# A change to a kernel

A Trainium2 kernel in Tile. Each change is traced through the code before it is run; then its result is given, and at the end why.

## The inputs

From the reference program:

~~~python
kernel_name = 'mk_hybrid_d2_jaxref_r8_9a4760'
~~~

The reference program's inputs, by name, type and shape:

~~~text
L0_attn_a_x: float32 [2, 512, 512]
L0_attn_a_Wq_d: float32 [512, 12]
L0_attn_a_bq_d: float32 [12]
L0_attn_a_W_qk: float32 [12, 128]
L0_attn_a_b_qk: float32 [128]
L0_attn_a_Wkv_d: float32 [512, 4]
L0_attn_a_bkv_d: float32 [4]
L0_attn_a_Wv_u: float32 [4, 512]
L0_attn_a_bv_u: float32 [512]
L0_attn_a_Wo: float32 [512, 512]
L0_attn_a_bo: float32 [512]
L0_attn_b_Wq: float32 [4096, 512]
L0_attn_b_Wkr: float32 [512, 512]
L0_attn_b_Wdk: float32 [512, 512]
L0_attn_b_Wupk: float32 [512, 512]
L0_attn_b_Wupv: float32 [1024, 512]
L0_attn_b_Wo: float32 [512, 4096]
L0_ffn_weight: float32 [512, 512]
L0_ffn_bias: float32 [512]
L0_ffn_lora_A: float32 [3, 16, 512]
L0_ffn_lora_B: float32 [3, 512, 16]
L0_ffn_lora_start_indices: int32 [4]
L1_attn_a_wq_a: float32 [192, 512]
L1_attn_a_q_norm_w: float32 [192]
L1_attn_a_wq_b: float32 [6144, 192]
L1_attn_a_wkv_a: float32 [128, 512]
L1_attn_a_kv_norm_w: float32 [64]
L1_attn_a_wkv_b: float32 [8192, 64]
L1_attn_a_wo: float32 [512, 4096]
L1_attn_b_qkv_w: float32 [512, 1536]
L1_attn_b_qkv_b: float32 [1536]
L1_attn_b_out_w: float32 [512, 512]
L1_attn_b_out_b: float32 [512]
L1_ffn_W_base: float32 [512, 512]
L1_ffn_b_base: float32 [512]
L1_ffn_W_router: float32 [8, 512]
L1_ffn_A: float32 [8, 16, 512]
L1_ffn_B: float32 [8, 512, 16]
~~~

## The kernel

This version passes the check below.

~~~python
from contextlib import ExitStack
import numpy as np
import concourse.bass as bass
import concourse.tile as tile
from concourse import mybir
from concourse._compat import with_exitstack
from concourse.masks import make_identity
F32 = mybir.dt.float32
I32 = mybir.dt.int32
AF = mybir.ActivationFunctionType
ALU = mybir.AluOpType
AX = mybir.AxisListType
B, S, D = 2, 512, 512
P = 128
NT = S // P
KC = D // P
NTILES = B * NT
H = 32
class Block:
    def __init__(self, ctx, tc, x, out):
        nc = self.nc = tc.nc
        self.tc = tc
        self.out = out
        pool = lambda name, bufs, **kw: ctx.enter_context(tc.tile_pool(name=name, bufs=bufs, **kw))
        self.const = pool("const", 1)
        self.w = pool("w", 2)
        self.work = pool("work", 2)
        self.small = pool("small", 6)
        self.psum = pool("psum", 2, space=bass.MemoryType.PSUM)
        self.x = []
        for t in range(NTILES):
            xt = self.const.tile([P, D], F32, tag=f"x{t}", name=f"x{t}")
            nc.sync.dma_start(out=xt, in_=x[t])
            self.x.append(xt)
        self.xT = [
            self.const.tile([P, KC, S], F32, tag=f"xT{b}", name=f"xT{b}") for b in range(B)
        ]
        self.ident = self.const.tile([P, P], F32, tag="ident", name="ident")
        make_identity(nc, self.ident)
        self.mhalf = self.const.tile([P, 1], F32, tag="mhalf", name="mhalf")
        nc.gpsimd.memset(self.mhalf, -0.5)
        self.masks = {}
        for name, value, width in (("where", -1e30, P), ("add", -66504.0, S)):
            m = self.const.tile([P, width], F32, tag=f"mask_{name}", name=f"mask_{name}")
            nc.gpsimd.memset(m, 0.0)
            nc.gpsimd.affine_select(
                out=m, in_=m, compare_op=ALU.is_ge, fill=value, base=0,
                pattern=[[-1, width]], channel_multiplier=1,
            )
            self.masks[name] = m
    def load(self, src, shape, tag, bufs=None, dtype=F32):
        t = self.w.tile(shape, dtype, tag=tag, name=tag, bufs=bufs)
        self.nc.sync.dma_start(out=t, in_=src)
        return t
    def load_row(self, src, width, tag, parts=P, dtype=F32):
        t = self.w.tile([parts, width], dtype, tag=tag, name=tag, bufs=1)
        self.nc.sync.dma_start(out=t, in_=src.broadcast_to([parts, width]))
        return t
    def bank(self, tag, bufs):
        return self.psum.tile([P, 512], F32, tag=tag, name=tag, bufs=bufs)
    def proj(self):
        return self.bank("pj", 2)
    def tr(self):
        return self.bank("tp", 2)
    def sc(self):
        return self.bank("sc", 3)
    def av(self):
        return self.bank("av", 1)
    def sm(self, width, tag):
        return self.small.tile([P, width], F32, tag=tag, name=tag)
    def chain(self, out, pairs):
        for i, (lhsT, rhs) in enumerate(pairs):
            self.nc.tensor.matmul(out, lhsT, rhs, start=(i == 0), stop=(i == len(pairs) - 1))
    def layernorm(self, t):
        nc = self.nc
        stats = self.sm(6, "ln_stats")
        nc.vector.bn_stats(stats, self.x[t])
        mv = self.sm(2, "ln_mv")
        nc.vector.bn_aggr(mv, stats)
        rstd = self.inv_sqrt(mv[:, 1:2], 1.0, 1e-5)
        xn = self.work.tile([P, D], F32, tag="xn", name="xn")
        nc.vector.tensor_scalar(xn, self.x[t], mv[:, 0:1], rstd, ALU.subtract, ALU.mult)
        tp = self.tr()
        for c in range(KC):
            nc.tensor.transpose(tp[:, bass.ts(c, P)], xn[:, bass.ts(c, P)], self.ident)
        nc.scalar.copy(
            self.xT[t // NT][:, :, bass.ts(t % NT, P)], tp.rearrange("p (c q) -> p c q", c=KC)
        )
    def inv_sqrt(self, v, scale, eps):
        ve = self.sm(1, "ve")
        self.nc.vector.tensor_scalar(ve, v, scale, eps, ALU.mult, ALU.add)
        r = self.sm(1, "rstd")
        self.nc.gpsimd.tensor_tensor(r, ve, self.mhalf, ALU.pow)
        return r
    def layernorm_all(self):
        for t in range(NTILES):
            self.layernorm(t)
    def add_bias(self, bias):
        for t in range(NTILES):
            self.nc.gpsimd.tensor_tensor(self.x[t], self.x[t], bias, ALU.add)
    def add_to_x(self, t, ps):
        self.nc.vector.tensor_tensor(self.x[t], ps, self.x[t], ALU.add)
    def softmax(self, qk, mask):
        nc = self.nc
        probs = self.work.tile([P, NT, S], F32, tag="probs", name="probs")
        for qt in range(NT):
            kv = (qt + 1) * P if mask == "where" else S
            ps = self.sc()
            lhsT, rhs = qk(qt, kv)
            nc.tensor.matmul(ps[:, :kv], lhsT, rhs, start=True, stop=True)
            if mask:
                part = ps[:, qt * P : kv]
                nc.vector.tensor_tensor(part, part, self.masks[mask][:, : kv - qt * P], ALU.add)
            nmax = self.sm(1, "nmax")
            nc.vector.tensor_reduce(nmax, ps[:, :kv], AX.X, ALU.max, negate=True)
            total = self.sm(1, "total")
            row = probs[:, qt, :kv]
            nc.scalar.activation(row, ps[:, :kv], AF.Exp, bias=nmax, scale=1.0, accum_out=total)
            inv = self.sm(1, "inv")
            nc.vector.reciprocal(inv, total)
            nc.gpsimd.tensor_scalar(row, row, inv, 1.0, ALU.mult, ALU.mult)
        return probs
    def attend(self, probs, values, out, causal, first=True, last=True):
        nc = self.nc
        pT = self.work.tile([P, NT, S], F32, tag="pT", name="pT")
        for kc in range(NT):
            q0 = kc if causal else 0
            tp = self.tr()
            for qt in range(q0, NT):
                nc.tensor.transpose(
                    tp[:, bass.ts(qt, P)], probs[:, qt, bass.ts(kc, P)], self.ident
                )
            copy = nc.scalar.copy if kc % 2 else nc.vector.tensor_copy
            copy(pT[:, kc, q0 * P :], tp[:, q0 * P :])
        for kc in range(NT):
            q0 = kc * P if causal else 0
            nc.tensor.matmul(
                out[:, q0:],
                values(kc),
                pT[:, kc, q0:],
                start=(first and kc == 0),
                stop=(last and kc == NT - 1),
            )
    @staticmethod
    def run_units(units):
        prev, hook = None, None
        for front, back, after in units:
            state = front()
            if hook:
                hook()
            hook = None
            if prev:
                prev[0](prev[1])
                hook = prev[2]
            prev = (back, state, after)
        if hook:
            hook()
        prev[0](prev[1])
        if prev[2]:
            prev[2]()
def attn_latent_small(k, a):
    nc, tc = k.nc, k.tc
    with ExitStack() as ctx:
        lp = ctx.enter_context(tc.tile_pool(name="a", bufs=2))
        one = lambda shape, tag: lp.tile(shape, F32, tag=tag, name=tag, bufs=1)
        wqd = k.load(a["a_wqd"], [P, KC, P], "w3", 6)
        wkvd = k.load(a["a_wkvd"], [P, KC, P], "w3", 6)
        wqk = k.load(a["a_wqk"], [P, 2, P], "a_wqk", 1)
        bqd = k.load(a["a_bqd"], [P, 1], "a_bqd", 1)
        bqk = k.load(a["a_bqk"], [P, 8], "a_bqk", 1)
        bkvc = k.load(a["a_bkvc"], [P, 1], "a_bkvc", 1)
        bkvr = k.load_row(a["a_bkvr"], 4, "a_bkvr")
        wvT = k.load(a["a_wvT"], [P, KC, 4], "a_wvT", 1)
        own = k.load(a["c_own"], [P, KC, H], "c_own", 1)
        bvu = k.load(a["a_bvu"], [P, KC], "a_bvu", 1)
        wo = k.load(a["a_wo"], [P, KC, D], "w8", 5)
        bo = k.load_row(a["a_bo"], D, "bias")
        spare = 4
        nm = []
        for i in range(3):
            m = one([P, NT, P], f"nm{i}")
            nc.gpsimd.memset(m, 0.0)
            nm.append(m)
        keys, qs, vals = [], [], []
        def prepare(b):
            for t in range(NT):
                k.layernorm(b * NT + t)
            xT = k.xT[b]
            ps = k.proj()
            k.chain(ps, [(wkvd[:, c], xT[:, c]) for c in range(KC)])
            ck = one([P, S], f"keys{b}")
            nc.vector.tensor_scalar(ck, ps, bkvc, None, ALU.add)
            keys.append(ck)
            ps = k.proj()
            k.chain(ps, [(wqd[:, c], xT[:, c]) for c in range(KC)])
            cq = one([P, S], "raw")
            nc.vector.tensor_scalar(cq, ps, bqd, None, ALU.add)
            q = one([P, 8, S], f"qs{b}")
            for t in range(8):
                g = t % 4
                rows = slice(32 * g, 32 * g + 32)
                ps = k.sc()
                nc.tensor.matmul(ps, wqk[rows, t // 4], cq[rows], start=True, stop=True)
                nc.vector.tensor_scalar(q[:, t], ps, bqk[:, t : t + 1], 0.5, ALU.add, ALU.mult)
            qs.append(q)
            vk = one([P, NT, 4, 32], f"vals{b}")
            nc.gpsimd.memset(vk, 0.0)
            for i in range(4):
                nc.gpsimd.memset(vk[:, :, i, 5 * i + 4 : 5 * i + 5], 1.0)
            ps = k.proj()
            for t in range(NT):
                k.chain(
                    ps[:, 4 * t : 4 * t + 4],
                    [(xT[:, c, bass.ts(t, P)], wkvd[:, c, 0:4]) for c in range(KC)],
                )
            for i in range(4):
                nc.vector.tensor_tensor(
                    vk[:, :, i, 5 * i : 5 * i + 4],
                    ps[:, : 4 * NT].rearrange("p (t d) -> p t d", d=4),
                    bkvr.unsqueeze(1).broadcast_to([P, NT, 4]),
                    ALU.add,
                )
            vals.append(vk)
        for b in range(B):
            prepare(b)
        wv_diag = one([P, KC, H, 4], "wv_diag")
        nc.vector.tensor_tensor(
            wv_diag,
            own.unsqueeze(3).broadcast_to([P, KC, H, 4]),
            wvT.unsqueeze(2).broadcast_to([P, KC, H, 4]),
            ALU.mult,
        )
        ps = k.proj()
        k.chain(ps, [(wv_diag[:, c].rearrange("p h d -> p (h d)"), wo[:, c]) for c in range(KC)])
        folded = one([P, D], "folded")
        nc.vector.tensor_copy(folded, ps)
        bv_rep = one([P, KC, P], "wv_diag")
        nc.vector.tensor_copy(bv_rep, bvu.unsqueeze(2).broadcast_to([P, KC, P]))
        ps = k.proj()
        k.chain(ps, [(bv_rep[:, c], wo[:, c]) for c in range(KC)])
        bias = one([P, D], "bias_all")
        nc.vector.tensor_tensor(bias, ps, bo, ALU.add)
        k.add_bias(bias)
        quartets = [(b, half, i) for b in range(B) for half in range(2) for i in range(4)]
        qm, probs, accs, ctxs = {}, {}, {}, {}
        rows = [slice(32 * g, 32 * g + 32) for g in range(4)]
        def scores(u, qt):
            b, half, i = quartets[u]
            q = qs[b][:, 4 * half + i]
            for g in range(4):
                ps = k.sc()
                nc.tensor.matmul(
                    ps, q[rows[g], bass.ts(qt, P)], keys[b][rows[g]], start=True, stop=True
                )
                at = 32 * g + spare
                nc.vector.tensor_reduce(
                    nm[u % 3][:, qt, at : at + 1], ps, AX.X, ALU.max, negate=True
                )
        def maxima(u):
            b, half, i = quartets[u]
            tp = k.tr()
            for qt in range(NT):
                nc.tensor.transpose(tp[:, bass.ts(qt, P)], nm[u % 3][:, qt], k.ident)
            t = lp.tile([P, S], F32, tag="qm", name="qm")
            nc.vector.tensor_tensor(t, tp, qs[b][:, 4 * half + i], ALU.add)
            qm[u] = t
        def transposed(u, kc):
            b, half, i = quartets[u]
            pt = k.work.tile([P, 4, S], F32, tag=("probs", "pT")[kc % 2], name="pt")
            probs[u, kc] = pt
            for g in range(4):
                ps = k.proj() if g % 2 else k.tr()
                nc.tensor.matmul(
                    ps, keys[b][rows[g], bass.ts(kc, P)], qm[u][rows[g]], start=True, stop=True
                )
                nc.scalar.activation(pt[:, g], ps, AF.Exp)
        def values(u, kc):
            b, half, i = quartets[u]
            if (i, kc) == (0, 0):
                accs[b, half] = k.av()
            acc = accs[b, half]
            pt = probs.pop((u, kc))
            for g in range(4):
                nc.tensor.matmul(
                    acc[rows[g]],
                    vals[b][:, kc, i],
                    pt[:, g],
                    start=((i, kc) == (0, 0)),
                    stop=((i, kc) == (3, NT - 1)),
                )
            if (i, kc) == (3, NT - 1):
                divide(b, half, acc)
        def divide(b, half, acc):
            raw = one([P, S], "raw")
            nc.scalar.copy(raw, acc)
            tp = k.tr()
            for qt in range(NT):
                nc.tensor.transpose(tp[:, bass.ts(qt, P)], raw[:, bass.ts(qt, P)], k.ident)
            part = tp.rearrange("p (n s) -> p n s", s=32)[:, :, 0:20].rearrange(
                "p n (i e) -> p n i e", e=5
            )
            inv = k.small.tile([P, 16, 4], F32, tag="inv_all", name="inv_all")
            nc.vector.reciprocal(inv, part[:, :, :, 4])
            if half == 0:
                ctxs[b] = one([P, 2, 16, 4, 4], "ctx")
            nc.vector.tensor_tensor(
                ctxs[b][:, half],
                part[:, :, :, 0:4],
                inv.unsqueeze(3).broadcast_to([P, 16, 4, 4]),
                ALU.mult,
            )
            if half == 1:
                project(b)
        def project(b):
            view = ctxs[b].rearrange("p e (t g) i d -> p t e (g i d)", g=4)
            flat = one([P, NT, P], "flat")
            nc.gpsimd.tensor_copy(flat.rearrange("p t (e f) -> p t e f", e=2), view)
            tp = k.tr()
            for t in range(NT):
                nc.tensor.transpose(tp[:, bass.ts(t, P)], flat[:, t], k.ident)
            ctxT = one([P, S], "ctxT")
            nc.scalar.copy(ctxT, tp)
            for t in range(NT):
                ps = k.proj()
                nc.tensor.matmul(ps, ctxT[:, bass.ts(t, P)], folded, start=True, stop=True)
                k.add_to_x(b * NT + t, ps)
        n = 4 * len(quartets)
        for s in range(n + 7):
            u, j = divmod(s - 5, 4)
            if j == 0 and 0 <= u < len(quartets):
                maxima(u)
            if s < n:
                scores(*divmod(s, 4))
            if 0 <= s - 6 < n:
                transposed(*divmod(s - 6, 4))
            if 0 <= s - 7 < n:
                values(*divmod(s - 7, 4))
def ffn_lora(k, a):
    nc, tc = k.nc, k.tc
    with ExitStack() as ctx:
        lp = ctx.enter_context(tc.tile_pool(name="f0", bufs=2))
        w = k.load(a["f0_w"], [P, KC, D], "w8", 5)
        la = k.load(a["f0_a"], [P, KC, 48], "w3", 6)
        lb = k.load(a["f0_b"], [48, D], "w3", 6)
        bias = k.load_row(a["f0_bias"], D, "bias")
        starts = k.load_row(a["f0_starts"], 4, "f0_starts", parts=48, dtype=I32)
        rows = k.load(a["c_lora"], [48, 3], "c_lora", 1)
        startf = lp.tile([48, 4], F32, tag="startf", name="startf")
        nc.vector.tensor_copy(startf, starts)
        coef = lp.tile([48, B], F32, tag="coef", name="coef")
        for b in range(B):
            c = lp.tile([48, 4], F32, tag="le", name="le")
            nc.vector.tensor_scalar(c, startf, float(b), None, ALU.is_le)
            r = lp.tile([48, 3], F32, tag="rank", name="rank")
            both = lp.tile([48, 2], F32, tag="both", name="both")
            nc.vector.tensor_tensor(both, c[:, 1:3], c[:, 2:4], ALU.mult)
            nc.vector.tensor_tensor(r[:, 0:2], c[:, 1:3], both, ALU.subtract)
            nc.vector.tensor_copy(r[:, 2:3], both[:, 1:2])
            nc.vector.tensor_tensor(r, r, rows, ALU.mult)
            nc.vector.tensor_reduce(coef[:, b : b + 1], r, AX.X, ALU.add)
        k.layernorm_all()
        k.add_bias(bias)
        for b in range(B):
            xT = k.xT[b]
            ps = k.proj()
            k.chain(ps[:48], [(la[:, c], xT[:, c]) for c in range(KC)])
            h = lp.tile([48, S], F32, tag="h", name="h")
            nc.vector.tensor_scalar(h, ps[:48], coef[:, b : b + 1], None, ALU.mult)
            for t in range(NT):
                cols = bass.ts(t, P)
                ps = k.sc()
                k.chain(ps, [(xT[:, c, cols], w[:, c]) for c in range(KC)] + [(h[:, cols], lb)])
                k.add_to_x(b * NT + t, ps)
def attn_gqa(k, a):
    nc, tc = k.nc, k.tc
    G, J = 8, 4
    with ExitStack() as ctx:
        lp = ctx.enter_context(tc.tile_pool(name="b", bufs=2))
        one = lambda shape, tag: lp.tile(shape, F32, tag=tag, name=tag, bufs=1)
        wdk = k.load(a["b_wdk"], [P, KC, D], "w8", 5)
        tables = {}
        for n in ("cosq", "sinq", "cosk", "sink"):
            tables[n] = one([P, S], n)
            nc.sync.dma_start(out=tables[n], in_=a["c_b_" + n])
        def load(g):
            return dict(
                wq=k.load(a["b_wq"][g], [P, KC, J * P], "w8", 5),
                wo=k.load(a["b_wo"][g], [P, J, D], "w8", 5),
                wkr=k.load(a["b_wkr"][g], [P, KC, P], "w3", 6),
                wupk=k.load(a["b_wupk"][g], [P, KC, P], "w3", 6),
                wupv=k.load(a["b_wupv"][g], [P, KC, P], "w3", 6),
            )
        w = load(0)
        k.layernorm_all()
        ckvT = []
        for b in range(B):
            ck = one([P, KC, S], f"ckvT{b}")
            for m in range(KC):
                ps = k.proj()
                k.chain(ps, [(wdk[:, c, bass.ts(m, P)], k.xT[b][:, c]) for c in range(KC)])
                nc.scalar.copy(ck[:, m], ps)
            ckvT.append(ck)
        def rope(ps, kind, out):
            cos, sin = tables["cos" + kind], tables["sin" + kind]
            t1 = lp.tile([P, S], F32, tag="t1", name="t1")
            t2 = lp.tile([P, S], F32, tag="t2", name="t2")
            nc.vector.tensor_tensor(t1, ps, cos, ALU.mult)
            nc.vector.tensor_tensor(t2[0:64], ps[64:128], sin[64:128], ALU.mult)
            nc.vector.tensor_tensor(t2[64:128], ps[0:64], sin[0:64], ALU.mult)
            nc.gpsimd.tensor_tensor(out, t1, t2, ALU.add)
        def prepare(w):
            kT, v = [], []
            for b in range(B):
                ps = k.proj()
                k.chain(
                    ps,
                    [(w["wkr"][:, c], k.xT[b][:, c]) for c in range(KC)]
                    + [(w["wupk"][:, c], ckvT[b][:, c]) for c in range(KC)],
                )
                kt = lp.tile([P, S], F32, tag=f"kT{b}", name=f"kT{b}")
                rope(ps, "k", kt)
                kT.append(kt)
                ps = k.proj()
                for t in range(NT):
                    k.chain(
                        ps[:, bass.ts(t, P)],
                        [(ckvT[b][:, c, bass.ts(t, P)], w["wupv"][:, c]) for c in range(KC)],
                    )
                vt = lp.tile([P, NT, P], F32, tag=f"v{b}", name=f"v{b}")
                nc.scalar.copy(vt.rearrange("p t d -> p (t d)"), ps)
                v.append(vt)
            return kT, v
        ctxs = {}
        def unit(w, kT, v, g, b, j):
            def front():
                ps = k.proj()
                k.chain(ps, [(w["wq"][:, c, bass.ts(j, P)], k.xT[b][:, c]) for c in range(KC)])
                q = lp.tile([P, S], F32, tag="q", name="q")
                rope(ps, "q", q)
                return k.softmax(lambda qt, kv: (q[:, bass.ts(qt, P)], kT[b][:, :kv]), "where")
            def back(probs):
                if j == 0:
                    ctxs[b] = lp.tile([P, J, S], F32, tag="ctxT", name="ctxT")
                av = k.av()
                k.attend(probs, lambda kc: v[b][:, kc], av, True)
                nc.scalar.copy(ctxs[b][:, j], av)
            def after():
                for t in range(NT):
                    ps = k.proj()
                    k.chain(ps, [(ctxs[b][:, i, bass.ts(t, P)], w["wo"][:, i]) for i in range(J)])
                    k.add_to_x(b * NT + t, ps)
            return front, back, after if j == J - 1 else None
        def units():
            nonlocal w
            for g in range(G):
                now = w
                if g + 1 < G:
                    w = load(g + 1)
                kT, v = prepare(now)
                for b in range(B):
                    for j in range(J):
                        yield unit(now, kT, v, g, b, j)
        k.run_units(units())
def attn_mla(k, a):
    nc, tc = k.nc, k.tc
    G, J = 8, 4
    QL, KL = 192, 64
    scale = float(1.0 / np.sqrt(np.float32(192)))
    with ExitStack() as ctx:
        lp = ctx.enter_context(tc.tile_pool(name="m", bufs=2))
        one = lambda shape, tag: lp.tile(shape, F32, tag=tag, name=tag, bufs=1)
        wa = k.load(a["m_wa"], [P, KC, QL + KL + 64], "w8", 5)
        nw = k.load_row(a["m_nw"], QL + KL, "m_nw")
        cosq, sinq = one([P, S], "cosq"), one([P, S], "sinq")
        nc.sync.dma_start(out=cosq[64:128], in_=a["c_m_cosq"])
        nc.sync.dma_start(out=sinq[64:128], in_=a["c_m_sinq"])
        cosk, sink = one([P, NT, 32], "cosk"), one([P, NT, 32], "sink")
        nc.sync.dma_start(out=cosk, in_=a["c_m_cosk"])
        nc.sync.dma_start(out=sink, in_=a["c_m_sink"])
        def load(g):
            w = dict(
                qn=k.load(a["m_wqn"][g], [P, J, QL], "w3", 6),
                wk=k.load(a["m_wk"][g], [P, J, KL], "w3", 6),
                wv=k.load(a["m_wv"][g], [P, J, KL], "w3", 6),
                wo=k.load(a["m_wo"][g], [P, J, D], "w8", 5),
                q0=lp.tile([P, J, P], F32, tag="q0", name="q0"),
                q1=lp.tile([64, J, P], F32, tag="q1", name="q1"),
            )
            nc.sync.dma_start(out=w["q0"][:, :, 64:128], in_=a["m_wpe0"][g])
            nc.sync.dma_start(out=w["q1"][:, :, 64:128], in_=a["m_wpe1"][g])
            return w
        w = load(0)
        k.layernorm_all()
        lat0 = [one([P, S], f"lat0_{b}") for b in range(B)]
        lat1 = [one([64, S], f"lat1_{b}") for b in range(B)]
        kT = [one([P, S], f"kT{b}") for b in range(B)]
        vals = [one([P, NT, KL], f"vals{b}") for b in range(B)]
        for t in range(NTILES):
            b, tt = divmod(t, NT)
            cols = bass.ts(tt, P)
            ps = k.proj()
            k.chain(ps[:, :320], [(k.xT[b][:, c, cols], wa[:, c]) for c in range(KC)])
            y = lp.tile([P, 320], F32, tag="y", name="y")
            for lo, hi in ((0, QL), (QL, QL + KL)):
                junk = lp.tile([P, QL], F32, tag="junk", name="junk")
                ss = k.sm(1, "ss")
                nc.scalar.activation(junk[:, : hi - lo], ps[:, lo:hi], AF.Square, accum_out=ss)
                r = k.inv_sqrt(ss, 1.0 / (hi - lo), 1e-6)
                nc.vector.scalar_tensor_tensor(
                    y[:, lo:hi], ps[:, lo:hi], r, nw[:, lo:hi], ALU.mult, ALU.mult
                )
            nc.vector.tensor_copy(vals[b][:, tt], y[:, QL : QL + KL])
            x1, x2 = ps[:, 256:288], ps[:, 288:320]
            co, si = cosk[:, tt], sink[:, tt]
            t1 = lp.tile([P, 4, 32], F32, tag="kr", name="kr")
            nc.vector.tensor_tensor(t1[:, 0], x1, co, ALU.mult)
            nc.vector.tensor_tensor(t1[:, 1], x2, si, ALU.mult)
            nc.vector.tensor_tensor(t1[:, 2], x1, si, ALU.mult)
            nc.vector.tensor_tensor(t1[:, 3], x2, co, ALU.mult)
            nc.vector.tensor_tensor(y[:, 256:288], t1[:, 0], t1[:, 1], ALU.subtract)
            nc.vector.tensor_tensor(y[:, 288:320], t1[:, 2], t1[:, 3], ALU.add)
            tp = k.tr()
            nc.tensor.transpose(tp[:, 0:P], y[:, 0:128], k.ident)
            nc.tensor.transpose(tp[:64, P : 2 * P], y[:, 128:192], k.ident)
            nc.tensor.transpose(tp[:, 2 * P : 3 * P], y[:, 192:320], k.ident)
            nc.scalar.copy(lat0[b][:, cols], tp[:, 0:P])
            nc.scalar.copy(lat1[b][:, cols], tp[:64, P : 2 * P])
            nc.scalar.copy(kT[b][:, cols], tp[:, 2 * P : 3 * P])
        def prepare(w):
            ps = k.proj()
            for j in range(J):
                nc.tensor.matmul(
                    ps[:, bass.ts(j, KL)], w["qn"][:, j, 0:P], w["wk"][:, j], start=True, stop=True
                )
            nc.vector.tensor_copy(
                w["q0"][:, :, 0:KL], ps[:, : J * KL].rearrange("p (j c) -> p j c", j=J)
            )
            ps = k.proj()
            for j in range(J):
                nc.tensor.matmul(
                    ps[:64, bass.ts(j, KL)], w["qn"][:, j, P:QL], w["wk"][:, j], start=True, stop=True
                )
            nc.vector.tensor_copy(
                w["q1"][:, :, 0:KL], ps[:64, : J * KL].rearrange("p (j c) -> p j c", j=J)
            )
            m = lp.tile([P, J // 2, D], F32, tag="fold", name="fold")
            for pair in range(J // 2):
                ps = k.proj()
                for e in range(2):
                    j = 2 * pair + e
                    nc.tensor.matmul(
                        ps[64 * e : 64 * e + 64], w["wv"][:, j], w["wo"][:, j], start=True, stop=True
                    )
                nc.scalar.copy(m[:, pair], ps)
            return m
        accs, ctxs = {}, {}
        def unit(w, m, b, j):
            pair, e = divmod(j, 2)
            def front():
                ps = k.proj()
                k.chain(ps, [(w["q0"][:, j], lat0[b]), (w["q1"][:, j], lat1[b])])
                q = lp.tile([P, S], F32, tag="q", name="q")
                t1 = lp.tile([P, S], F32, tag="t1", name="t1")
                t2 = lp.tile([P, S], F32, tag="t2", name="t2")
                nc.scalar.mul(q[0:64], ps[0:64], scale)
                pe = slice(64, 128)
                nc.vector.tensor_tensor(t1[pe], ps[pe], cosq[pe], ALU.mult)
                nc.vector.tensor_tensor(t2[64:96], ps[96:128], sinq[96:128], ALU.mult)
                nc.vector.tensor_tensor(t2[96:128], ps[64:96], sinq[64:96], ALU.mult)
                nc.gpsimd.tensor_tensor(q[pe], t1[pe], t2[pe], ALU.add)
                return k.softmax(lambda qt, kv: (q[:, bass.ts(qt, P)], kT[b][:, :kv]), "where")
            def back(probs):
                if j == 0:
                    ctxs[b] = lp.tile([P, J // 2, S], F32, tag="ctxT", name="ctxT")
                if e == 0:
                    accs[b] = k.av()
                k.attend(
                    probs, lambda kc: vals[b][:, kc], accs[b][64 * e : 64 * e + 64], True
                )
                if e == 1:
                    nc.scalar.copy(ctxs[b][:, pair], accs[b])
            def after():
                for t in range(NT):
                    ps = k.proj()
                    k.chain(ps, [(ctxs[b][:, i, bass.ts(t, P)], m[:, i]) for i in range(J // 2)])
                    k.add_to_x(b * NT + t, ps)
            return front, back, after if j == J - 1 else None
        def units():
            nonlocal w
            for g in range(G):
                now = w
                if g + 1 < G:
                    w = load(g + 1)
                m = prepare(now)
                for b in range(B):
                    for j in range(J):
                        yield unit(now, m, b, j)
        k.run_units(units())
def ffn_moe(k, a, last=False):
    nc, tc = k.nc, k.tc
    E, R = 8, 16
    with ExitStack() as ctx:
        lp = ctx.enter_context(tc.tile_pool(name="f1", bufs=3))
        w = k.load(a["f1_w"], [P, KC, D], "w8", 5)
        war = k.load(a["f1_ar"], [P, KC, E * R + E], "w3", 6)
        wb = k.load(a["f1_b"], [P, D], "w3", 6)
        bias = k.load_row(a["f1_bias"], D, "bias")
        order = k.load_row(a["c_order"], E, "c_order")
        k.layernorm_all()
        k.add_bias(bias)
        def best(p, name):
            top = k.sm(1, name)
            nc.vector.tensor_reduce(top, p, AX.X, ALU.max)
            cand = lp.tile([P, E], F32, tag="cand", name="cand")
            nc.vector.scalar_tensor_tensor(cand, p, top, order, ALU.is_equal, ALU.mult)
            first = k.sm(1, "first")
            nc.vector.tensor_reduce(first, cand, AX.X, ALU.max)
            hot = lp.tile([P, E], F32, tag="hot" + name, name="hot" + name)
            nc.vector.tensor_scalar(hot, cand, first, None, ALU.is_equal)
            return top, hot
        def front(t):
            b, cols = t // NT, bass.ts(t % NT, P)
            ps = k.proj()
            k.chain(ps[:, : E * R + E], [(k.xT[b][:, c, cols], war[:, c]) for c in range(KC)])
            logits = ps[:, E * R : E * R + E]
            nmax = k.sm(1, "nmax")
            nc.vector.tensor_reduce(nmax, logits, AX.X, ALU.max, negate=True)
            p = lp.tile([P, E], F32, tag="p", name="p")
            nc.scalar.activation(p, logits, AF.Exp, bias=nmax, scale=1.0)
            p1, hot1 = best(p, "p1")
            rest = lp.tile([P, E], F32, tag="rest", name="rest")
            nc.vector.scalar_tensor_tensor(rest, hot1, -2.0, p, ALU.mult, ALU.add)
            p2, hot2 = best(rest, "p2")
            both = k.sm(1, "both")
            nc.vector.tensor_tensor(both, p1, p2, ALU.add)
            inv = k.sm(1, "inv")
            nc.vector.reciprocal(inv, both)
            c1 = lp.tile([P, E], F32, tag="c1", name="c1")
            nc.vector.tensor_scalar(c1, hot1, p1, None, ALU.mult)
            c2 = lp.tile([P, E], F32, tag="c2", name="c2")
            nc.vector.scalar_tensor_tensor(c2, hot2, p2, c1, ALU.mult, ALU.add)
            comb = lp.tile([P, E], F32, tag="comb", name="comb")
            nc.vector.tensor_scalar(comb, c2, inv, 2.0, ALU.mult, ALU.mult)
            hw = lp.tile([P, E, R], F32, tag="hw", name="hw")
            nc.vector.tensor_tensor(
                hw,
                ps[:, : E * R].rearrange("p (e r) -> p e r", e=E),
                comb.unsqueeze(2).broadcast_to([P, E, R]),
                ALU.mult,
            )
            return hw
        def back(t, hw):
            b, cols = t // NT, bass.ts(t % NT, P)
            tp = k.tr()
            nc.tensor.transpose(tp[:, :P], hw.rearrange("p e r -> p (e r)"), k.ident)
            hT = lp.tile([P, P], F32, tag="hT", name="hT")
            nc.scalar.copy(hT, tp[:, :P])
            ps = k.sc()
            k.chain(ps, [(k.xT[b][:, c, cols], w[:, c]) for c in range(KC)] + [(hT, wb)])
            k.add_to_x(t, ps)
            if last:
                nc.sync.dma_start(out=k.out[t], in_=k.x[t])
        prev = None
        for t in range(NTILES):
            hw = front(t)
            if prev is not None:
                back(*prev)
            prev = (t, hw)
        back(*prev)
def attn_mha(k, a):
    nc, tc = k.nc, k.tc
    T = 4
    scale = 0.25
    with ExitStack() as ctx:
        lp = ctx.enter_context(tc.tile_pool(name="h", bufs=2))
        one = lambda shape, tag: lp.tile(shape, F32, tag=tag, name=tag, bufs=1)
        wq = k.load(a["h_wq"], [P, KC, D], "w8", 5)
        wk = k.load(a["h_wk"], [P, KC, D], "w8", 5)
        wv = k.load(a["h_wv"], [P, KC, D], "w8", 5)
        wo = k.load(a["h_wo"], [P, T, D], "w8", 5)
        bq = k.load(a["h_bq"], [P, T], "h_bq", 1)
        bk = k.load(a["h_bk"], [P, T], "h_bk", 1)
        bv = k.load_row(a["h_bv"], D, "h_bv")
        bo = k.load_row(a["h_bo"], D, "bias")
        turn = k.load(a["c_turn"], [P, P], "w3", 6)
        parity = k.load(a["c_parity"], [P, 2], "c_parity", 1)
        tables = {}
        for n in ("cos", "sin"):
            tables[n] = one([P, S], n)
            nc.sync.dma_start(out=tables[n], in_=a["c_h_" + n])
        k.layernorm_all()
        k.add_bias(bo)
        def rotated(b, w, bias, tt, out):
            ps = k.proj()
            k.chain(ps, [(w[:, c, bass.ts(tt, P)], k.xT[b][:, c]) for c in range(KC)])
            y = lp.tile([P, S], F32, tag="y", name="y")
            nc.scalar.activation(y, ps, AF.Identity, bias=bias[:, tt : tt + 1], scale=1.0)
            ps = k.proj()
            nc.tensor.matmul(ps, turn, y, start=True, stop=True)
            t2 = lp.tile([P, S], F32, tag="t2", name="t2")
            nc.vector.tensor_tensor(t2, ps, tables["sin"], ALU.mult)
            nc.gpsimd.tensor_tensor(out, y, tables["cos"], ALU.mult)
            nc.gpsimd.tensor_tensor(out, out, t2, ALU.add)
        def values(b):
            v = lp.tile([P, NT, H, 32], F32, tag="v", name="v")
            nc.gpsimd.memset(v, 0.0)
            for t in range(NT):
                ps = k.proj()
                k.chain(ps, [(k.xT[b][:, c, bass.ts(t, P)], wv[:, c]) for c in range(KC)])
                for e in range(2):
                    pick = lambda z: z.rearrange("p (n e d) -> p n e d", e=2, d=16)[:, :, e]
                    nc.vector.tensor_tensor(
                        v[:, t].rearrange("p (n e) s -> p n e s", e=2)[:, :, e, 16 * e : 16 * e + 16],
                        pick(ps),
                        pick(bv),
                        ALU.add,
                    )
            return v
        def heads(b, tt):
            q = lp.tile([P, S], F32, tag="q", name="q")
            rotated(b, wq, bq, tt, q)
            kr = lp.tile([P, S], F32, tag="kr", name="kr")
            rotated(b, wk, bk, tt, kr)
            kk = lp.tile([P, 2, S], F32, tag="kk", name="kk")
            for e in range(2):
                nc.gpsimd.tensor_scalar(
                    kk[:, e], kr, parity[:, e : e + 1], scale, ALU.mult, ALU.mult
                )
            return q, kk
        accs, ctxs = {}, {}
        def unit(b, tt, n, q, kk, v):
            g, e = divmod(n, 2)
            rows = slice(32 * g, 32 * g + 32)
            def front():
                return k.softmax(
                    lambda qt, kv: (q[rows, bass.ts(qt, P)], kk[rows, e, :kv]), "add"
                )
            def back(probs):
                if tt == 0 and n == 0:
                    ctxs[b] = one([P, T, S], "ctxT")
                if n == 0:
                    accs[b] = k.av()
                k.attend(
                    probs,
                    lambda kc: v[:, kc, 8 * tt + n],
                    accs[b][rows],
                    False,
                    first=(e == 0),
                    last=(e == 1),
                )
                if n == 7:
                    nc.scalar.copy(ctxs[b][:, tt], accs[b])
            def after():
                for t in range(NT):
                    ps = k.proj()
                    k.chain(ps, [(ctxs[b][:, i, bass.ts(t, P)], wo[:, i]) for i in range(T)])
                    k.add_to_x(b * NT + t, ps)
            return front, back, after if (tt, n) == (T - 1, 7) else None
        def units():
            for b in range(B):
                v = values(b)
                for tt in range(T):
                    q, kk = heads(b, tt)
                    for n in range(8):
                        yield unit(b, tt, n, q, kk, v)
        k.run_units(units())
@with_exitstack
def kernel_body(ctx: ExitStack, tc: tile.TileContext, a: dict, out: bass.AP):
    k = Block(ctx, tc, a["x"], out)
    attn_latent_small(k, a)
    ffn_lora(k, a)
    attn_gqa(k, a)
    ffn_lora(k, a)
    attn_mla(k, a)
    ffn_moe(k, a)
    attn_mha(k, a)
    ffn_moe(k, a, last=True)
def _kmajor(w):
    return w.reshape(-1, P, w.shape[-1]).transpose(1, 0, 2)
def _constants():
    p = np.arange(P)
    f = np.float32
    c = {}
    c["c_own"] = (
        np.arange(H)[None, None, :] == (np.arange(KC)[None, :, None] * 8 + p[:, None, None] // 16)
    ).astype(f)
    c["c_lora"] = (np.arange(48)[:, None] // 16 == np.arange(3)).astype(f)
    c["c_order"] = (8.0 - np.arange(8, dtype=f))[None, :]
    c["c_parity"] = ((p[:, None] // 16) % 2 == np.arange(2)).astype(f)
    turn = np.zeros((P, P), f)
    for m in range(P):
        if m % 16 < 8:
            turn[m + 8, m] = -1.0
        else:
            turn[m - 8, m] = 1.0
    c["c_turn"] = turn
    pos = np.arange(S, dtype=f)
    inv = (1.0 / 10000.0 ** (np.arange(0, 128, 2, dtype=f) / f(128))).astype(f)
    ang = np.outer(pos, inv).astype(f)
    cos = np.concatenate([np.cos(ang), np.cos(ang)], -1).T
    sin = np.concatenate([np.sin(ang), -np.sin(ang)], -1).T
    scale = f(1.0) / np.sqrt(f(128))
    rot = (np.arange(64) < 32)[:, None]
    rot = np.concatenate([rot, rot])
    c["c_b_cosq"], c["c_b_sinq"] = cos * scale, sin * scale
    c["c_b_cosk"], c["c_b_sink"] = np.where(rot, cos, f(1)), np.where(rot, sin, f(0))
    inv = (1.0 / 10000.0 ** (np.arange(0, 64, 2, dtype=f) / f(64))).astype(f)
    ang = np.outer(pos, inv).astype(f)
    cos, sin = np.cos(ang), np.sin(ang)
    scale = f(1.0) / np.sqrt(f(192))
    c["c_m_cosq"] = np.concatenate([cos, cos], -1).T * scale
    c["c_m_sinq"] = np.concatenate([sin, -sin], -1).T * scale
    c["c_m_cosk"] = cos.reshape(NT, P, 32).transpose(1, 0, 2)
    c["c_m_sink"] = sin.reshape(NT, P, 32).transpose(1, 0, 2)
    inv = (1.0 / 10000.0 ** (np.arange(0, 8, dtype=f) / f(8))).astype(f)
    ang = np.outer(pos, inv).astype(f)
    cos, sin = np.tile(np.cos(ang), (1, 16)).T, np.tile(np.sin(ang), (1, 16)).T
    c["c_h_cos"], c["c_h_sin"] = cos, sin
    return {n: np.ascontiguousarray(v, dtype=f) for n, v in c.items()}
def _layout(i):
    o = {}
    o["x"] = i["L0_attn_a_x"].reshape(NTILES, P, D)
    wide = lambda w, n: np.pad(w, ((0, 0), (0, 32 - n)))
    wide = lambda w, n: np.pad(w, ((0, 0), (0, 32 - n)))
    wide = lambda w, n: np.pad(w, ((0, 0), (0, 32 - n)))
    o["a_wqd"] = _kmajor(np.tile(wide(i["L0_attn_a_Wq_d"], 12), 4))
    o["a_bqd"] = np.tile(np.pad(i["L0_attn_a_bq_d"], (0, 20)), 4).reshape(P, 1)
    o["a_wkvd"] = _kmajor(np.tile(wide(i["L0_attn_a_Wkv_d"], 4), 4))
    spare = np.zeros(28, np.float32)
    spare[0] = 1.0
    o["a_bkvc"] = np.tile(np.concatenate([i["L0_attn_a_bkv_d"], spare]), 4).reshape(P, 1)
    o["a_bkvr"] = i["L0_attn_a_bkv_d"].reshape(1, 4)
    wqk = i["L0_attn_a_W_qk"].reshape(12, 2, 4, 4, 4).transpose(0, 1, 3, 2, 4)
    wqk = np.pad(wqk, ((0, 20), (0, 0), (0, 0), (0, 0), (0, 28))).reshape(32, 2, 4, P)
    o["a_wqk"] = wqk.transpose(2, 0, 1, 3).reshape(P, 2, P)
    bqk = i["L0_attn_a_b_qk"].reshape(2, 4, 4, 4).transpose(0, 2, 1, 3)
    o["a_bqk"] = np.pad(bqk, ((0, 0), (0, 0), (0, 0), (0, 28))).reshape(8, P).T
    o["a_wvT"] = _kmajor(i["L0_attn_a_Wv_u"].T)
    o["a_bvu"] = i["L0_attn_a_bv_u"].reshape(KC, P).T
    o["a_wo"] = _kmajor(i["L0_attn_a_Wo"])
    o["a_bo"] = i["L0_attn_a_bo"].reshape(1, D)
    o["f0_w"] = _kmajor(i["L0_ffn_weight"].T)
    o["f0_bias"] = i["L0_ffn_bias"].reshape(1, D)
    o["f0_a"] = _kmajor(i["L0_ffn_lora_A"].reshape(48, D).T)
    o["f0_b"] = i["L0_ffn_lora_B"].transpose(0, 2, 1).reshape(48, D)
    o["f0_starts"] = i["L0_ffn_lora_start_indices"].reshape(1, 4)
    heads = lambda w, n: w.reshape(n, w.shape[0] // n, w.shape[1])
    groups = lambda w: w.transpose(0, 2, 1).reshape(8, KC, P, -1).transpose(0, 2, 1, 3)
    o["b_wdk"] = _kmajor(i["L0_attn_b_Wdk"].T)
    o["b_wq"] = groups(heads(i["L0_attn_b_Wq"], 8))
    for name, at, src in (("b_wkr", 0, "L0_attn_b_Wkr"), ("b_wupk", 32, "L0_attn_b_Wupk")):
        w = heads(i[src], 8)
        pad = np.zeros((8, P, D), w.dtype)
        pad[:, at : at + 32] = w[:, :32]
        pad[:, at + 64 : at + 96] = w[:, 32:]
        o[name] = groups(pad)
    o["b_wupv"] = groups(heads(i["L0_attn_b_Wupv"], 8))
    o["b_wo"] = i["L0_attn_b_Wo"].T.reshape(8, 4, P, D).transpose(0, 2, 1, 3)
    deal = lambda w, ax: np.concatenate(
        [w.take(range(0, 64, 2), ax), w.take(range(1, 64, 2), ax)], ax
    )
    wkva = i["L1_attn_a_wkv_a"]
    o["m_wa"] = _kmajor(
        np.concatenate([i["L1_attn_a_wq_a"], wkva[:64], deal(wkva[64:], 0)]).T
    )
    o["m_nw"] = np.concatenate([i["L1_attn_a_q_norm_w"], i["L1_attn_a_kv_norm_w"]]).reshape(1, 256)
    wqb = i["L1_attn_a_wq_b"].reshape(8, 4, 192, 192)
    o["m_wqn"] = wqb[:, :, :128].transpose(0, 2, 1, 3)
    wpe = deal(wqb[:, :, 128:], 2).transpose(0, 3, 1, 2)
    o["m_wpe0"], o["m_wpe1"] = wpe[:, :128], wpe[:, 128:]
    wkvb = i["L1_attn_a_wkv_b"].reshape(8, 4, 256, 64)
    o["m_wk"] = wkvb[:, :, :128].transpose(0, 2, 1, 3)
    o["m_wv"] = wkvb[:, :, 128:].transpose(0, 2, 1, 3)
    o["m_wo"] = i["L1_attn_a_wo"].T.reshape(8, 4, P, D).transpose(0, 2, 1, 3)
    o["f1_w"] = _kmajor(i["L1_ffn_W_base"].T)
    o["f1_ar"] = _kmajor(np.concatenate([i["L1_ffn_A"].reshape(P, D), i["L1_ffn_W_router"]]).T)
    o["f1_b"] = i["L1_ffn_B"].transpose(0, 2, 1).reshape(P, D)
    o["f1_bias"] = i["L1_ffn_b_base"].reshape(1, D)
    wqkv, bqkv = i["L1_attn_b_qkv_w"], i["L1_attn_b_qkv_b"]
    for n, name in enumerate("qkv"):
        o["h_w" + name] = _kmajor(wqkv[:, n * D : (n + 1) * D])
    o["h_bq"] = bqkv[:D].reshape(KC, P).T
    o["h_bk"] = bqkv[D : 2 * D].reshape(KC, P).T
    o["h_bv"] = bqkv[2 * D :].reshape(1, D)
    o["h_wo"] = _kmajor(i["L1_attn_b_out_w"])
    o["h_bo"] = i["L1_attn_b_out_b"].reshape(1, D)
    return o
def kernel(**inputs):
    import concourse.bacc as bacc
    from concourse.bass_utils import run_bass_kernel_spmd
    inputs = {n: np.asarray(v) for n, v in inputs.items()}
    arrays = {n: np.ascontiguousarray(v) for n, v in _layout(inputs).items()}
    arrays |= _constants()
    nc = bacc.Bacc("TRN2", target_bir_lowering=False, num_devices=1)
    aps = {
        n: nc.dram_tensor(f"in_{n}", v.shape, mybir.dt.from_np(v.dtype), kind="ExternalInput").ap()
        for n, v in arrays.items()
    }
    out = nc.dram_tensor("out_0", (NTILES, P, D), F32, kind="ExternalOutput").ap()
    with tile.TileContext(nc) as tc:
        kernel_body(tc, aps, out)
    r = run_bass_kernel_spmd(nc, [{f"in_{n}": v for n, v in arrays.items()}], core_ids=[0])
    return r.results[0]["out_0"].reshape(B, S, D)
~~~

## The check

Each version is built for the chip and then run in the instruction-level simulator with its race detector on. The run must end, and the outputs must be finite and agree with the reference within bounds. A version can fail by a data race, a semaphore race, a deadlock, NaN or inf, wrong values, a read of memory that it has not written, or a refusal by the build. The simulator fills memory that was never written with NaN and refuses most reads of bytes that still belong to an earlier tile. Tile gives a tile its slot at its first write; tiles of one tag take their slots in the order in which the code first writes them, while other ready work may be reordered; a deadlock over slots is found when the kernel is built.

## Change 1, to the kernel above

~~~diff
--- before.py
+++ after.py
@@ -27,6 +27,7 @@
         self.work = pool("work", 2)
         self.small = pool("small", 6)
         self.psum = pool("psum", 2, space=bass.MemoryType.PSUM)
+        self.turns = 0
         self.x = []
         for t in range(NTILES):
             xt = self.const.tile([P, D], F32, tag=f"x{t}", name=f"x{t}")
@@ -66,6 +67,12 @@
         return self.bank("sc", 3)
     def av(self):
         return self.bank("av", 1)
+    def turn(self):
+        self.turns = (self.turns + 1) % 8
+        tag, bufs = (
+            ("sc", 3), ("pj", 2), ("tp", 2), ("sc", 3), ("pj", 2), ("tp", 2), ("sc", 3), ("av", 1)
+        )[self.turns]
+        return self.bank(tag, bufs)
     def sm(self, width, tag):
         return self.small.tile([P, width], F32, tag=tag, name=tag)
     def chain(self, out, pairs):
@@ -142,6 +149,34 @@
                 stop=(last and kc == NT - 1),
             )
     @staticmethod
+    def run_quartets(n, score, maxima, transposed, values, after):
+        due = []
+        for u in range(-1, n + 1):
+            pieces = [due.pop(0)] if due else []
+            for j in range(NT):
+                for m, (kind, g) in enumerate(
+                    ((0, 0), (1, 1), (0, 2), (1, 3), (0, 1), (1, 0), (0, 3), (1, 2))
+                    if j
+                    else ((0, 0), (0, 1), (0, 2), (0, 3), (1, 0), (1, 1), (1, 2), (1, 3))
+                ):
+                    if kind == 0 and u + 1 < n:
+                        score(u + 1, j, g)
+                    if kind == 1 and 0 <= u < n:
+                        transposed(u, j, g)
+                if pieces and j < 3:
+                    of, done = pieces[0]
+                    if done < len(after):
+                        after[done](of)
+                        pieces[0] = (of, done + 1)
+            for of, done in pieces:
+                for f in after[done:]:
+                    f(of)
+            if 0 <= u < n:
+                values(u)
+                due.append((u, 0))
+            if u + 1 < n:
+                maxima(u + 1)
+    @staticmethod
     def run_units(units):
         prev, hook = None, None
         for front, back, after in units:
@@ -177,7 +212,7 @@
         bo = k.load_row(a["a_bo"], D, "bias")
         spare = 4
         nm = []
-        for i in range(3):
+        for i in range(2):
             m = one([P, NT, P], f"nm{i}")
             nc.gpsimd.memset(m, 0.0)
             nm.append(m)
@@ -242,58 +277,65 @@
         nc.vector.tensor_tensor(bias, ps, bo, ALU.add)
         k.add_bias(bias)
         quartets = [(b, half, i) for b in range(B) for half in range(2) for i in range(4)]
-        qm, probs, accs, ctxs = {}, {}, {}, {}
+        qm, probs, sums, ctxs = {}, {}, {}, {}
         rows = [slice(32 * g, 32 * g + 32) for g in range(4)]
-        def scores(u, qt):
+        def score(u, qt, g):
             b, half, i = quartets[u]
-            q = qs[b][:, 4 * half + i]
-            for g in range(4):
-                ps = k.sc()
-                nc.tensor.matmul(
-                    ps, q[rows[g], bass.ts(qt, P)], keys[b][rows[g]], start=True, stop=True
-                )
-                at = 32 * g + spare
-                nc.vector.tensor_reduce(
-                    nm[u % 3][:, qt, at : at + 1], ps, AX.X, ALU.max, negate=True
-                )
+            ps = k.turn()
+            nc.tensor.matmul(
+                ps,
+                qs[b][rows[g], 4 * half + i, bass.ts(qt, P)],
+                keys[b][rows[g]],
+                start=True,
+                stop=True,
+            )
+            at = 32 * g + spare
+            nc.vector.tensor_reduce(
+                nm[u % 2][:, qt, at : at + 1], ps, AX.X, ALU.max, negate=True
+            )
         def maxima(u):
             b, half, i = quartets[u]
-            tp = k.tr()
+            tp = k.turn()
             for qt in range(NT):
-                nc.tensor.transpose(tp[:, bass.ts(qt, P)], nm[u % 3][:, qt], k.ident)
+                nc.tensor.transpose(tp[:, bass.ts(qt, P)], nm[u % 2][:, qt], k.ident)
             t = lp.tile([P, S], F32, tag="qm", name="qm")
             nc.vector.tensor_tensor(t, tp, qs[b][:, 4 * half + i], ALU.add)
             qm[u] = t
-        def transposed(u, kc):
+        def transposed(u, kc, g):
             b, half, i = quartets[u]
-            pt = k.work.tile([P, 4, S], F32, tag=("probs", "pT")[kc % 2], name="pt")
-            probs[u, kc] = pt
-            for g in range(4):
-                ps = k.proj() if g % 2 else k.tr()
-                nc.tensor.matmul(
-                    ps, keys[b][rows[g], bass.ts(kc, P)], qm[u][rows[g]], start=True, stop=True
-                )
-                nc.scalar.activation(pt[:, g], ps, AF.Exp)
-        def values(u, kc):
+            if (u, kc) not in probs:
+                tag, bufs = (("probs", 2), ("pT", 2), ("w8", 5))[(4 * u + kc) % 3]
+                pool = k.w if tag == "w8" else k.work
+                probs[u, kc] = pool.tile([P, 4, S], F32, tag=tag, name="pt", bufs=bufs)
+            ps = k.turn()
+            nc.tensor.matmul(
+                ps, keys[b][rows[g], bass.ts(kc, P)], qm[u][rows[g]], start=True, stop=True
+            )
+            nc.scalar.activation(probs[u, kc][:, g], ps, AF.Exp)
+        def values(u):
             b, half, i = quartets[u]
-            if (i, kc) == (0, 0):
-                accs[b, half] = k.av()
-            acc = accs[b, half]
-            pt = probs.pop((u, kc))
-            for g in range(4):
-                nc.tensor.matmul(
-                    acc[rows[g]],
-                    vals[b][:, kc, i],
-                    pt[:, g],
-                    start=((i, kc) == (0, 0)),
-                    stop=((i, kc) == (3, NT - 1)),
-                )
-            if (i, kc) == (3, NT - 1):
-                divide(b, half, acc)
-        def divide(b, half, acc):
-            raw = one([P, S], "raw")
-            nc.scalar.copy(raw, acc)
-            tp = k.tr()
+            acc = k.turn()
+            for kc in range(NT):
+                pt = probs.pop((u, kc))
+                for g in range(4):
+                    nc.tensor.matmul(
+                        acc[rows[g]],
+                        vals[b][:, kc, i],
+                        pt[:, g],
+                        start=(kc == 0),
+                        stop=(kc == NT - 1),
+                    )
+            if i == 0:
+                sums[b, half] = one([P, S], "raw")
+                nc.scalar.copy(sums[b, half], acc)
+            else:
+                nc.vector.tensor_tensor(sums[b, half], acc, sums[b, half], ALU.add)
+        def divide(u):
+            b, half, i = quartets[u]
+            if i < 3:
+                return
+            raw = sums[b, half]
+            tp = k.turn()
             for qt in range(NT):
                 nc.tensor.transpose(tp[:, bass.ts(qt, P)], raw[:, bass.ts(qt, P)], k.ident)
             part = tp.rearrange("p (n s) -> p n s", s=32)[:, :, 0:20].rearrange(
@@ -309,32 +351,32 @@
                 inv.unsqueeze(3).broadcast_to([P, 16, 4, 4]),
                 ALU.mult,
             )
-            if half == 1:
-                project(b)
-        def project(b):
+        def flatten(u):
+            b, half, i = quartets[u]
+            if (half, i) != (1, 3):
+                return
             view = ctxs[b].rearrange("p e (t g) i d -> p t e (g i d)", g=4)
             flat = one([P, NT, P], "flat")
             nc.gpsimd.tensor_copy(flat.rearrange("p t (e f) -> p t e f", e=2), view)
-            tp = k.tr()
+            ctxs[b] = flat
+        def project(u):
+            b, half, i = quartets[u]
+            if (half, i) != (1, 3):
+                return
+            flat = ctxs[b]
+            tp = k.turn()
             for t in range(NT):
                 nc.tensor.transpose(tp[:, bass.ts(t, P)], flat[:, t], k.ident)
             ctxT = one([P, S], "ctxT")
             nc.scalar.copy(ctxT, tp)
             for t in range(NT):
-                ps = k.proj()
+                ps = k.turn()
                 nc.tensor.matmul(ps, ctxT[:, bass.ts(t, P)], folded, start=True, stop=True)
                 k.add_to_x(b * NT + t, ps)
-        n = 4 * len(quartets)
-        for s in range(n + 7):
-            u, j = divmod(s - 5, 4)
-            if j == 0 and 0 <= u < len(quartets):
-                maxima(u)
-            if s < n:
-                scores(*divmod(s, 4))
-            if 0 <= s - 6 < n:
-                transposed(*divmod(s - 6, 4))
-            if 0 <= s - 7 < n:
-                values(*divmod(s - 7, 4))
+        with tc.manual_schedule(engines={mybir.EngineType.PE}):
+            k.run_quartets(
+                len(quartets), score, maxima, transposed, values, [divide, flatten, project]
+            )
 def ffn_lora(k, a):
     nc, tc = k.nc, k.tc
     with ExitStack() as ctx:
~~~

### Trace

1. Diff, in order.
   - `Block.__init__`: adds the Python counter `self.turns = 0`; no memory.
   - `turn()`: steps the counter modulo 8 and hands out a bank under `sc` (3), `pj` (2), `tp` (2) or `av` (1).
   - `run_quartets`: new driver over u from -1 to n.
   - `nm`: two buffers instead of three.
   - `score`, `maxima`, `transposed`: one group per call, banks from `turn()`, `nm[u % 2]`, and `pt` tiles spread over `probs`, `pT` and `w8`.
   - `values`: one bank per quartet, summed in the SBUF tile `raw` (`sums`).
   - `divide`, `flatten`, `project`: split into deferred pieces.
   - The old pipeline loop goes; the new one sits inside `tc.manual_schedule(engines={mybir.EngineType.PE})`.

2. Bank rotation. The counter is raised before use, so calls 1 to 8 give pj, tp, sc, pj, tp, sc, av, sc. That is 3 sc, 2 pj, 2 tp and 1 av, equal to the four `bufs`. All eight banks are used and the sequence of tags repeats every eight calls. The Trainium skill gives 8 banks of 2 KiB per partition, and `bank` asks for 512 fp32, one bank. The PSUM total is unchanged, so no space is added.

3. Driver trips, n = 16. At u = -1 only `score(0, j, g)` runs, 16 calls, then `maxima(0)`. At u = 0, `score(1, ...)` interleaves with `transposed(0, ...)`, then `values(0)` and `maxima(1)`. At u = 15 there are no scores; all 16 `transposed(15, ...)` run, then `values(15)`, and (15, 0) is queued. At u = 16 only the queued piece runs: `divide`, `flatten`, `project` at j = 0, 1, 2. For j > 0 the kind-1 groups are 1, 3, 0, 2 and the kind-0 groups are 0, 2, 1, 3, so every g appears once. No quartet or group is dropped.

4. Does `nm[u % 2]` get overwritten early? `score(u+1)` runs in trip u and writes the buffer last read by `maxima(u-1)`, traced at the end of trip u-2. Trip 1 writes `nm[0]` for quartet 2, and `maxima(0)` read it in trip -1. The reader comes first in the code, so Tile orders the reduce behind those transposes. The columns other than `32 * g + 4` keep the memset zero, and all 16 columns in use are rewritten each quartet. Two buffers are enough.

5. `qm` has the pool default of 2. `qm[u+1]` is first written at the end of trip u and takes the slot of `qm[u-1]`, whose last readers are the `transposed(u-1)` matmuls of trip u-1. Those are earlier in PE order, so the slot comes free without any later PE instruction.

6. `pt` slots. Index 4u+kc modulo 3: u = 0 gives probs, pT, w8, probs; u = 1 gives pT, w8, probs, pT; u = 2 gives w8, probs, pT, w8. No quartet needs more than two of one tag, and the limits are 2, 2 and 5. Can an exp wait for a slot held by its own quartet, while `values(u)` waits for that exp? At u = 1, pT is needed twice; the one earlier pT tile (index 1) was read by `values(0)` before trip 1. At u = 3, indices 12 to 15 are probs, pT, w8, probs, and all earlier tiles have been read by `values(2)`. Every holder is released by a PE instruction earlier in the fixed order. In `w8`, `wo` is read by the folding chains before the block, and the later FFN weights come after in code. Size is 4 x 512 x 4 = 8 KiB, the same as `[P, KC, D]`. Each of the four `pt` planes is written by one exp before `values` reads it.

7. Fixed PE order against bank release. A bank for call c is free at the latest once the readers of call c-8 and of the calls before it are done. Those readers are a DVE reduce (into standing `nm`), an ACT exp (slot from step 6), the `qm` add (step 5), the `sums` update, the `divide` arithmetic, the `ctxT` copy or `add_to_x`. None needs a PE instruction that stands after call c. `project` uses five calls: its transposes need `flat`, which needs `ctx`, which needs the `divide` transposes two pieces earlier. No loop of waits forms.

8. `values` accumulation. Previously `acc` carried sixteen products per group over four i. Now each quartet uses `start=(kc == 0)` and `stop=(kc == NT - 1)` in its own bank. Four groups open in one bank: does one start wipe another's partial sum? The Trainium skill (PSUM page) says first_mm clears bits over the bank times the 32-partition quadrants written, and that groups in different quadrants are independent. `rows[g]` is exactly quadrant g, and `vals[b][:, kc, i]` has 32 columns. The groups stay separate, and every bank row is written before it is read.

9. The sum over i. `vals` has nonzero columns only at 5i to 5i+4 and memset zeros elsewhere, so each quartet's acc is finite on all 128 rows. i = 0 writes all of `raw` through `nc.scalar.copy`; i = 1, 2, 3 add in place with one PSUM and one SBUF input, which is legal on VectorE. Each i contributes its own columns, giving the same matrix as before.

10. Lifetime of `raw`, one buffer. `cq` held it in `prepare` and is read by matmuls before the block. `sums[0,0]` starts at the end of trip 0, and `divide(3)` reads it at j = 0 of trip 4; `sums[0,1]` is first written at the end of trip 4. The read precedes the next first write in the code and on PE, so neither stale data nor a slot cycle appears.

11. `ctx`, `flat`, `ctxT`, one buffer each. `divide(3)` creates `ctx` in trip 4, `divide(7)` fills half 1 in trip 8, `flatten(7)` copies it and sets `ctxs[0] = flat`, and `project(7)` reads `flat`. Batch 1 creates `ctx` in trip 12, after that copy. Both halves are written before `flatten`. GpSimd touches only SBUF here.

12. Row-tile concurrency. Neighbouring calls now use different row groups, and the PSUM page warns of collisions when different row tiles write one bank. Each score or exp matmul has its own live bank, and a bank is handed on only after its reader has finished, which follows its matmul. Collisions are closed.

13. Names: `accs`, `k.tr()` and `k.proj()` are gone from the rewritten parts; `probs.pop((u, kc))` matches the key made in `transposed`. The local `turn` in `attn_mha` does not touch the method. `manual_schedule` is not described in the printed lines; nothing there contradicts its use.

14. Weighing: the riskiest access is the exp into the recycled `probs`, `pT` and `w8` slots under a fixed PE order. It is closed by `values(u)` standing before trip u+1 with at most two tiles of a tag per quartet. The remaining doubt is the scheduling block itself. The forecast is that the version builds, finishes and matches.

Verdict before the run: it passes the check (chance of passing: 86 in 100).

### Result

The version passed the check. It also gave the right result on a Trainium2 chip.

## Why change 1 passed

A near version read memory that it had not written, or went out of bounds:

~~~text
RuntimeError: Attempt to read data for sbuf tensor pt_520 (id: 89) accessed memory that's uninitialized
~~~

From that version to this one:

~~~diff
--- before.py
+++ after.py
@@ -304,5 +304,5 @@
         def transposed(u, kc, g):
             b, half, i = quartets[u]
-            if g == 0 or (u, kc) not in probs:
+            if (u, kc) not in probs:
                 tag, bufs = (("probs", 2), ("pT", 2), ("w8", 5))[(4 * u + kc) % 3]
                 pool = k.w if tag == "w8" else k.work
~~~

The change is easiest to break in how a `pt` tile is opened. `run_quartets` calls `transposed` for `j` = 0 with g = 0, 1, 2, 3, but for `j` = 1 to 3 the pairs of kind 1 come as g = 1, 3, 0, 2. The tile is therefore opened by g = 1 there, and g = 0 is the third caller. `if (u, kc) not in probs:` opens exactly one tile whichever group comes first, so four exps fill all four planes before `values` reads `pt[:, g]`.

The near version differs only in `if g == 0 or (u, kc) not in probs:`. For `j` = 1 to 3 it takes a second tile when g = 0 arrives and overwrites the entry in `probs`. Planes 1 and 3 stay in the dropped tile; the new one receives only planes 0 and 2. `values` then reads planes 1 and 3 of a tile where nothing wrote them, which fits "sbuf tensor pt_520 ... uninitialized"; the message names a `pt` tile, while the plane and instruction are likely, not printed.

The deciding rule, that memory must be written before it is read, comes from the check and the message; the call order comes from the code. The chip run also gave the right result.

The trace in hindsight. Step 3 lists the order "1, 3, 0, 2", and step 6 says "Each of the four `pt` planes is written by one exp before `values` reads it"; together these decide the case. Step 6 does not quote the `not in probs` guard that makes it true under that order, and step 14 ranks slot recycling as riskier. Recounted: eight calls give 3 sc, 2 pj, 2 tp, 1 av; `project` takes five calls; no quartet takes more than two `pt` tiles of a tag. Step 13 leaves `manual_schedule` open because its body is not printed; the result settles that it builds and finishes here.

To carry over. When a loop's visiting order is permuted, check that a tile created on first use is keyed on its absence and not on a particular index, and that every plane read later was written into that same tile.
